# A first complete raw-Bass version of the four-stage conditional residual block: folded LoRA, two gathered token-mixing layers and paged windowed attention with cache write-back

A Trainium2 kernel in raw Bass, reviewed for correctness before it was run.

## The reference

~~~python
import numpy as np
import jax
import jax.numpy as jnp
def _softmax(x, axis=-1):
    return jax.nn.softmax(x, axis=axis)
def _gelu(x):
    return jax.nn.gelu(x, approximate=True)
def _silu(x):
    return jax.nn.silu(x)
def _sigmoid(x):
    return jax.nn.sigmoid(x)
def _layernorm(x, axis=-1, eps=1e-05):
    m = jnp.mean(x, axis=axis, keepdims=True)
    v = jnp.var(x, axis=axis, keepdims=True)
    return (x - m) / jnp.sqrt(v + eps)
def _scatter_add(tgt, idx, src, axis=0):
    return tgt.at[idx].add(src)
def _segment_sum(src, seg, n):
    return jax.ops.segment_sum(src, seg, n)
kernel_name = 'mk_cond_resid_d4_seqx_r8_0b0ad2'
def setup_inputs(seed: int=0):
    np.random.seed(seed)
    _w = jnp.asarray
    def _rec_inputs():
        import jax
        import jax.numpy as jnp
        _rk = jax.random.key(seed)
        x = -0.000125 + 0.9999 * jax.random.normal(jax.random.fold_in(_rk, 1), (32, 32, 256), jnp.float32)
        _lenS = 32 - jax.random.randint(jax.random.fold_in(_rk, 7), (32,), 0, max(1, 32 // 4) + 1, jnp.int32)
        _lenS2 = 32 - jax.random.randint(jax.random.fold_in(_rk, 8), (32,), 0, max(1, 32 // 4) + 1, jnp.int32)
        itok_B_0_3 = jax.random.randint(jax.random.fold_in(_rk, 11), (32,), 0, 4, jnp.int32)
        itok_B_0_7 = jax.random.randint(jax.random.fold_in(_rk, 12), (32,), 0, 8, jnp.int32)
        itok_B_1_198 = jax.random.randint(jax.random.fold_in(_rk, 13), (32,), 1, 199, jnp.int32)
        itok_Bx257_0_4111 = jax.random.randint(jax.random.fold_in(_rk, 14), (32, 257), 0, 514, jnp.int32)
        itok_B_37_3939 = jax.random.randint(jax.random.fold_in(_rk, 15), (32,), 37, 3940, jnp.int32)
        return (x, itok_B_0_3, itok_B_0_7, itok_B_1_198, itok_Bx257_0_4111, itok_B_37_3939)
    x, itok_B_0_3, itok_B_0_7, itok_B_1_198, itok_Bx257_0_4111, itok_B_37_3939 = _rec_inputs()
    def _L0_cond_setup():
        import jax, jax.numpy as jnp
        import numpy as np
        B, S, D_IN, D_OUT, R, E = (8, 256, 256, 256, 16, 4)
        key = jax.random.key(seed)
        ks = jax.random.split(key, 7)
        x = jax.random.normal(ks[0], (B, S, D_IN), dtype=jnp.float32)
        W_base = jax.random.normal(ks[1], (D_OUT, D_IN), dtype=jnp.float32) * 0.02
        Wt = jax.random.normal(ks[2], (D_IN, D_IN), dtype=jnp.float32) * 0.02
        A = jax.random.normal(ks[3], (E, R, D_IN), dtype=jnp.float32) * 0.02
        B_w = jax.random.normal(ks[4], (E, D_OUT, R), dtype=jnp.float32) * 0.02
        Wp = jax.random.normal(ks[5], (D_OUT, D_OUT), dtype=jnp.float32) * 0.02
        scaling = jnp.ones((E,), dtype=jnp.float32)
        adapter_idx = jax.random.randint(ks[6], (B,), 0, E)
        return {'x': x, 'W_base': W_base, 'Wt': Wt, 'A': A, 'B_w': B_w, 'Wp': Wp, 'scaling': scaling, 'adapter_idx': adapter_idx}
    _L0_cond_all = _L0_cond_setup()
    _L0_cond_in = {k: v for k, v in _L0_cond_all.items() if k in ('W_base', 'Wt', 'A', 'B_w', 'Wp', 'scaling')}
    del _L0_cond_all
    def _L1_cond_setup():
        import jax, jax.numpy as jnp
        import numpy as np
        B, C, D, T, N_SUBJECTS = (128, 32, 32, 256, 8)
        key = jax.random.key(seed)
        kx, ks, kw = jax.random.split(key, 3)
        x = jax.random.normal(kx, (B, C, T), dtype=jnp.float32)
        subjects = jax.random.randint(ks, (B,), 0, N_SUBJECTS, dtype=jnp.int64)
        weights = jax.random.normal(kw, (N_SUBJECTS, C, D), dtype=jnp.float32) * (1.0 / C ** 0.5)
        return {'x': x, 'subjects': subjects, 'weights': weights}
    _L1_cond_all = _L1_cond_setup()
    _L1_cond_in = {k: v for k, v in _L1_cond_all.items() if k in ('weights',)}
    del _L1_cond_all
    def _L2_cond_setup():
        import jax, jax.numpy as jnp
        import numpy as np
        B, C, T = (128, 32, 256)
        S, D = (200, 32)
        key = jax.random.key(seed)
        k1, k2, k3 = jax.random.split(key, 3)
        x = jax.random.normal(k1, (B, C, T), dtype=jnp.float32)
        conditions = jax.random.randint(k2, (B,), 0, S, dtype=jnp.int64)
        weights = jax.random.normal(k3, (S, C, D), dtype=jnp.float32) / jnp.sqrt(jnp.float32(C))
        return {'x': x, 'conditions': conditions, 'weights': weights}
    _L2_cond_all = _L2_cond_setup()
    _L2_cond_in = {k: v for k, v in _L2_cond_all.items() if k in ('weights',)}
    del _L2_cond_all
    def _L3_cond_setup():
        import jax, jax.numpy as jnp
        import numpy as np
        H, G, HD = (8, 4, 32)
        GSZ = H // G
        BLOCK = 16
        WINDOW = 128
        SCALE = 256.0 ** (-0.5)
        EPS = 1e-06
        THETA = 10000.0
        B, T, D = (16, 4, 256)
        NBLK = 257
        def _rms(x, scale):
            var = jnp.mean(x * x, axis=-1, keepdims=True)
            return x * jax.lax.rsqrt(var + EPS) * (1.0 + scale)
        def _rope(x, pos):
            half = HD // 2
            inv = 1.0 / THETA ** (jnp.arange(half, dtype=jnp.float32) / half)
            ang = pos[:, :, None].astype(jnp.float32) * inv
            cos = jnp.cos(ang)[:, None, :, :]
            sin = jnp.sin(ang)[:, None, :, :]
            x1, x2 = (x[..., :half], x[..., half:])
            return jnp.concatenate([x1 * cos - x2 * sin, x2 * cos + x1 * sin], axis=-1)
        key = jax.random.key(seed)
        ks = jax.random.split(key, 10)
        inv_d = 1.0 / np.sqrt(D)
        return {'x': jax.random.normal(ks[0], (B, T, D), jnp.float32), 'Wq': jax.random.normal(ks[1], (H * HD, D), jnp.float32) * inv_d, 'Wk': jax.random.normal(ks[2], (G * HD, D), jnp.float32) * inv_d, 'Wv': jax.random.normal(ks[3], (G * HD, D), jnp.float32) * inv_d, 'Wo': jax.random.normal(ks[4], (D, H * HD), jnp.float32) * inv_d, 'q_norm_scale': jax.random.normal(ks[5], (HD,), jnp.float32) * 0.02, 'k_norm_scale': jax.random.normal(ks[6], (HD,), jnp.float32) * 0.02, 'k_blocks': jax.random.normal(ks[7], (B * NBLK, G, BLOCK, HD), jnp.float32), 'v_blocks': jax.random.normal(ks[8], (B * NBLK, G, BLOCK, HD), jnp.float32), 'block_tables': jnp.arange(B * NBLK, dtype=jnp.int32).reshape(B, NBLK), 'kv_lens': jax.random.randint(ks[9], (B,), 0, 512, dtype=jnp.int32)}
    _L3_cond_all = _L3_cond_setup()
    _L3_cond_in = {k: v for k, v in _L3_cond_all.items() if k in ('Wq', 'Wk', 'Wv', 'Wo', 'q_norm_scale', 'k_norm_scale', 'k_blocks', 'v_blocks')}
    del _L3_cond_all
    return {'x': x, 'itok_B_0_3': itok_B_0_3, 'itok_B_0_7': itok_B_0_7, 'itok_B_1_198': itok_B_1_198, 'itok_Bx257_0_4111': itok_Bx257_0_4111, 'itok_B_37_3939': itok_B_37_3939, 'L0_cond_W_base': _L0_cond_in['W_base'], 'L0_cond_Wt': _L0_cond_in['Wt'], 'L0_cond_A': _L0_cond_in['A'], 'L0_cond_B_w': _L0_cond_in['B_w'], 'L0_cond_Wp': _L0_cond_in['Wp'], 'L0_cond_scaling': _L0_cond_in['scaling'], 'L1_cond_weights': _L1_cond_in['weights'], 'L2_cond_weights': _L2_cond_in['weights'], 'L3_cond_Wq': _L3_cond_in['Wq'], 'L3_cond_Wk': _L3_cond_in['Wk'], 'L3_cond_Wv': _L3_cond_in['Wv'], 'L3_cond_Wo': _L3_cond_in['Wo'], 'L3_cond_q_norm_scale': _L3_cond_in['q_norm_scale'], 'L3_cond_k_norm_scale': _L3_cond_in['k_norm_scale'], 'L3_cond_k_blocks': _L3_cond_in['k_blocks'], 'L3_cond_v_blocks': _L3_cond_in['v_blocks']}
def reference(x, itok_B_0_3, itok_B_0_7, itok_B_1_198, itok_Bx257_0_4111, itok_B_37_3939, L0_cond_W_base, L0_cond_Wt, L0_cond_A, L0_cond_B_w, L0_cond_Wp, L0_cond_scaling, L1_cond_weights, L2_cond_weights, L3_cond_Wq, L3_cond_Wk, L3_cond_Wv, L3_cond_Wo, L3_cond_q_norm_scale, L3_cond_k_norm_scale, L3_cond_k_blocks, L3_cond_v_blocks):
    import jax
    import jax.numpy as jnp
    def _L0_cond_ref(x, W_base, Wt, A, B_w, Wp, scaling, adapter_idx):
        import jax, jax.numpy as jnp
        import numpy as np
        B, S, D_IN, D_OUT, R, E = (8, 256, 256, 256, 16, 4)
        base = jnp.einsum('bsi,oi->bso', x, W_base)
        h = jnp.einsum('bsi,ji->bsj', x, Wt)
        Ab = A[adapter_idx]
        Bb = B_w[adapter_idx]
        sc = scaling[adapter_idx]
        z = jnp.einsum('bsj,brj->bsr', h, Ab)
        l = jnp.einsum('bsr,bor->bso', z, Bb)
        lora_out = jnp.einsum('bso,po->bsp', l, Wp) * sc[:, None, None]
        return base + lora_out
    def _L1_cond_ref(x, subjects, weights):
        import jax, jax.numpy as jnp
        import numpy as np
        B, C, D, T, N_SUBJECTS = (128, 32, 32, 256, 8)
        w = weights[subjects]
        out = jnp.einsum('bct,bcd->bdt', x, w)
        return out
    def _L2_cond_ref(x, conditions, weights):
        import jax, jax.numpy as jnp
        import numpy as np
        B, C, T = (128, 32, 256)
        S, D = (200, 32)
        w = weights[conditions]
        return jnp.einsum('bct,bcd->bdt', x, w)
    def _L3_cond_ref(x, Wq, Wk, Wv, Wo, q_norm_scale, k_norm_scale, k_blocks, v_blocks, block_tables, kv_lens):
        import jax, jax.numpy as jnp
        import numpy as np
        H, G, HD = (8, 4, 32)
        GSZ = H // G
        BLOCK = 16
        WINDOW = 128
        SCALE = 256.0 ** (-0.5)
        EPS = 1e-06
        THETA = 10000.0
        B, T, D = (16, 4, 256)
        NBLK = 257
        def _rms(x, scale):
            var = jnp.mean(x * x, axis=-1, keepdims=True)
            return x * jax.lax.rsqrt(var + EPS) * (1.0 + scale)
        def _rope(x, pos):
            half = HD // 2
            inv = 1.0 / THETA ** (jnp.arange(half, dtype=jnp.float32) / half)
            ang = pos[:, :, None].astype(jnp.float32) * inv
            cos = jnp.cos(ang)[:, None, :, :]
            sin = jnp.sin(ang)[:, None, :, :]
            x1, x2 = (x[..., :half], x[..., half:])
            return jnp.concatenate([x1 * cos - x2 * sin, x2 * cos + x1 * sin], axis=-1)
        Bx, Tx, _ = x.shape
        q = jnp.einsum('btd,od->bto', x, Wq).reshape(Bx, Tx, H, HD).transpose(0, 2, 1, 3)
        k = jnp.einsum('btd,od->bto', x, Wk).reshape(Bx, Tx, G, HD).transpose(0, 2, 1, 3)
        v = jnp.einsum('btd,od->bto', x, Wv).reshape(Bx, Tx, G, HD).transpose(0, 2, 1, 3)
        q = _rms(q, q_norm_scale)
        k = _rms(k, k_norm_scale)
        pos = kv_lens[:, None] + jnp.arange(Tx, dtype=jnp.int32)
        q = _rope(q, pos)
        k = _rope(k, pos)
        slot = pos // BLOCK
        off = pos % BLOCK
        blk = jnp.take_along_axis(block_tables, slot, axis=1)
        k_blocks = k_blocks.at[blk, :, off, :].set(k.transpose(0, 2, 1, 3))
        v_blocks = v_blocks.at[blk, :, off, :].set(v.transpose(0, 2, 1, 3))
        k_all = k_blocks[block_tables].transpose(0, 2, 1, 3, 4).reshape(Bx, G, -1, HD)
        v_all = v_blocks[block_tables].transpose(0, 2, 1, 3, 4).reshape(Bx, G, -1, HD)
        S = k_all.shape[2]
        qg = q.reshape(Bx, G, GSZ, Tx, HD)
        scores = jnp.einsum('bghtd,bgsd->bghts', qg, k_all) * SCALE
        kpos = jnp.arange(S, dtype=jnp.int32)
        allowed = (kpos[None, None, :] <= pos[:, :, None]) & (kpos[None, None, :] > pos[:, :, None] - WINDOW)
        scores = jnp.where(allowed[:, None, None, :, :], scores, -jnp.inf)
        p = jax.nn.softmax(scores, axis=-1)
        o = jnp.einsum('bghts,bgsd->bghtd', p, v_all).reshape(Bx, H, Tx, HD)
        o = o.transpose(0, 2, 1, 3).reshape(Bx, Tx, H * HD)
        return jnp.einsum('bto,do->btd', o, Wo)
    x = x + _L0_cond_ref(x, L0_cond_W_base, L0_cond_Wt, L0_cond_A, L0_cond_B_w, L0_cond_Wp, L0_cond_scaling, itok_B_0_3)
    x = x + _L1_cond_ref(x, itok_B_0_7, L1_cond_weights)
    x = x + _L2_cond_ref(x, itok_B_1_198, L2_cond_weights)
    x = x + _L3_cond_ref(x, L3_cond_Wq, L3_cond_Wk, L3_cond_Wv, L3_cond_Wo, L3_cond_q_norm_scale, L3_cond_k_norm_scale, L3_cond_k_blocks, L3_cond_v_blocks, itok_Bx257_0_4111, itok_B_37_3939)
    return x
_drawn_inputs = setup_inputs
def setup_inputs(seed=0):
    import zlib
    import numpy as np
    out = dict(_drawn_inputs(seed))
    spreads = {'L0_cond_scaling': (1.0, 0.6)}
    factors = {'L0_cond_Wt': 8.0,
     'L0_cond_A': 8.0,
     'L0_cond_B_w': 8.0,
     'L0_cond_Wp': 8.0,
     'L3_cond_Wk': 13.059,
     'L3_cond_q_norm_scale': 64.0,
     'L3_cond_k_norm_scale': 64.0,
     'L3_cond_k_blocks': 28.246,
     'L0_cond_W_base': 2.868,
     'L3_cond_Wq': 3.862,
     'L3_cond_v_blocks': 8.0}
    for name, (base, spread) in spreads.items():
        noise = np.random.default_rng([zlib.crc32(name.encode()), seed]).standard_normal(out[name].shape)
        drawn = base * np.exp(spread * noise) if base else spread * noise
        out[name] = jnp.asarray(drawn.astype(out[name].dtype))
    for name, factor in factors.items():
        out[name] = (out[name] * factor).astype(out[name].dtype)
    return out
~~~

## The kernel

A first version; none has passed the check yet.

The kernel runs all four residual stages in one hand-synchronised program over eight tiles of 128 tokens. The LoRA factors are pre-multiplied, and the two per-batch mixing layers become one block-diagonal matrix `M_sb` per tile. For attention, each batch gathers its 128 earlier cache rows through the block table. Rows written by any batch's new tokens, last writer winning, are replaced by a second bounds-checked gather from `new_rows`. Scores, softmax and values then run as a software pipeline over 32 batches across the tensor, scalar and vector engines.

~~~python
from contextlib import ExitStack
import concourse.bass as bass
import numpy as np
from concourse import mybir
ALU = mybir.AluOpType
ACT = mybir.ActivationFunctionType
F32 = mybir.dt.float32
BF16 = mybir.dt.bfloat16
I32 = mybir.dt.int32
U32 = mybir.dt.uint32
AX_X = mybir.AxisListType.X
B, T, D = 32, 32, 256
P = 128
BT = P // T
TILES = B // BT
TOK = B * T
C = D // P
E, R = 4, 16
ER = E * R
G, HH, HD = 4, 2, 32
HALF = HD // 2
KW = G * HD
QW = HH * KW
HEADS = G * HH + G
WINDOW = 128
BLOCK = 16
SLOTS = 257
LOOK = 12
BACK = WINDOW // BLOCK
RUNS = 3
NCOL = B + TILES
KEYS = WINDOW + T
EPS = 1e-6
SCALE = float(D) ** -0.5
MASKED = -1e30
BIAS = float(1 << 17)
NONE = float(1 << 20)
MAGIC = 12582912.0
TWO_PI = (6.28125, 0.0019350051879882812, 3.019916050561552e-07)
PI_SAFE = 3.1415925
CONST = {}
_at = 0
for _name, _n in (("ident", P), ("slot", SLOTS), ("look", LOOK), ("target", 3), ("offset", NCOL),
                  ("t", 1), ("inv", HALF), ("same", P), ("pick", 4 * TILES), ("adapter", 1),
                  ("order", RUNS * B), ("threshold", 1), ("key", WINDOW)):
    CONST[_name] = (_at, _n)
    _at += _n
CONST_W = _at
def constants():
    p = np.arange(P)
    c = np.zeros((P, CONST_W), np.float32)
    def put(name, v):
        a, n = CONST[name]
        c[:, a:a + n] = v
    put("ident", np.eye(P))
    put("slot", np.arange(SLOTS)[None])
    put("look", np.arange(LOOK)[None])
    put("target", (p // B)[:, None] + 4 * np.arange(3)[None] - BACK)
    put("offset", np.concatenate([np.repeat(p[:, None], B, 1), np.repeat(WINDOW + p[:, None] % T, TILES, 1)], 1))
    put("t", (p % T)[:, None])
    put("inv", (np.float32(1.0) / np.float32(10000.0) ** (np.arange(HALF, dtype=np.float32) / np.float32(HALF)))[None])
    put("same", ((p[:, None] % B) % BT == p[None] // T))
    rb = np.arange(4 * TILES)
    put("pick", (p[:, None] // B == rb[None] // TILES) & ((p[:, None] % B) // BT == rb[None] % TILES))
    put("adapter", (p // R)[:, None])
    i, b = np.arange(RUNS * B) // B, np.arange(RUNS * B) % B
    put("order", (T * b + BLOCK * i)[None] + BIAS)
    put("threshold", np.full((P, 1), WINDOW))
    put("key", np.arange(WINDOW)[None])
    return c
def mask_constants():
    import ml_dtypes
    t, key = np.arange(T)[:, None], np.arange(KEYS)[None]
    band = np.where((key > t) & (key <= t + WINDOW), 0.0, MASKED)
    sel = np.zeros((2, 32, B, G, T))
    sel[0] = np.eye(T)[:, None, None, :]
    sel[1] = np.eye(B)[:, :, None, None]
    return band.astype(ml_dtypes.bfloat16), sel.reshape(64, B * P).astype(ml_dtypes.bfloat16)
def free(ap, *dims):
    return bass.AP(tensor=ap.tensor, offset=ap.offset, ap=[list(ap.ap[0])] + [list(d) for d in dims])
def dram(ap, *dims):
    return bass.AP(tensor=ap.tensor, offset=ap.offset, ap=[list(d) for d in dims])
def cond_resid_kernel(nc, xT, lens, lens_tile, table, adapter_idx, w1_idx, w2_idx, WbT, Wt, AT, Bo, WpT,
                      scaling, W1T, W2, WqkvT, WoT, q_scale, k_scale, cache, const, band, select,
                      new_rows, w1_rows, w2_rows, out):
    with ExitStack() as ctx:
        def sb(name, shape, dt=F32):
            return ctx.enter_context(nc.sbuf_tensor(name, shape, dt))
        def sem(name):
            return ctx.enter_context(nc.semaphore(name))
        bank = [ctx.enter_context(nc.psum_tensor(f"bank{i}", [P, 512], F32)) for i in range(8)]
        cst = sb("cst", [P, CONST_W])
        lens_rb = sb("lens_rb", [P, 1], I32)
        lens_col = sb("lens_col", [P, NCOL], I32)
        lens_dyn = sb("lens_dyn", [64, 1], I32)
        lens_dyn_f = sb("lens_dyn_f", [64, 1])
        tab = sb("tab", [P, SLOTS], I32)
        idx1 = sb("idx1", [B, 1], I32)
        idx2 = sb("idx2", [B, 1], I32)
        idx0 = sb("idx0", [ER, B], I32)
        scal = sb("scal", [ER, 1])
        xT_sb = sb("xT_sb", [P, C, TOK])
        Wb_sb = sb("Wb_sb", [P, C, D])
        Wt_sb = sb("Wt_sb", [P, C, D])
        AT_sb = sb("AT_sb", [P, C, ER])
        Bo_sb = sb("Bo_sb", [P, C, ER])
        Wp_sb = sb("Wp_sb", [P, C, D])
        Wqkv_sb = sb("Wqkv_sb", [P, C, QW + 2 * KW])
        Wo_sb = sb("Wo_sb", [P, HH, D])
        nscale = sb("nscale", [P, 2, HD])
        maskr = sb("maskr", [P, KEYS], BF16)
        sel_sb = sb("sel_sb", [P, B, P], BF16)
        slot0 = sb("slot0", [P, 1], I32)
        target = sb("target", [P, 3])
        junk = sb("junk", [P, 3, SLOTS])
        looked = sb("looked", [P, 3])
        look_all = sb("look_all", [P, 3, P])
        look_own = sb("look_own", [P, 3, 4 * TILES])
        ones = sb("ones", [P, P])
        inblk = sb("inblk", [P, NCOL], I32)
        place = sb("place", [P, NCOL], I32)
        slot_of = sb("slot_of", [P, NCOL], I32)
        off_of = sb("off_of", [P, NCOL], I32)
        hit = sb("hit", [P, LOOK, NCOL])
        block_of = sb("block_of", [P, NCOL])
        row_of = sb("row_of", [P, NCOL])
        hist_idx = sb("hist_idx", [P, B], I32)
        run_lo = sb("run_lo", [P, RUNS, B])
        run_hi = sb("run_hi", [P, RUNS, B])
        run_shift = sb("run_shift", [P, RUNS, B])
        above = sb("above", [P, 8, RUNS * B])
        match = sb("match", [P, 8, RUNS * B])
        best = sb("best", [P, NCOL])
        nobody = sb("nobody", [P, NCOL])
        patch_idx = sb("patch_idx", [P, NCOL], I32)
        pos = sb("pos", [P, TILES])
        ang = sb("ang", [P, TILES, 2, HALF])
        turns = sb("turns", [P, TILES, 2, HALF])
        cossin = sb("cossin", [P, TILES, 2, HALF])
        plus1 = sb("plus1", [P, 2, HD])
        cross1 = sb("cross1", [P, 2, HD])
        rot_same = sb("rot_same", [P, TILES, 2, HD])
        rot_cross = sb("rot_cross", [P, TILES, 2, HD])
        mask0 = sb("mask0", [ER, B])
        AW_sb = sb("AW_sb", [P, C, ER])
        C_sb = sb("C_sb", [ER, D])
        zm = sb("zm", [ER, TOK])
        w1_sb = sb("w1_sb", [B, T * T])
        w2_sb = sb("w2_sb", [B, T * T])
        bd1 = sb("bd1", [P, TILES, P])
        bd2 = sb("bd2", [P, TILES, P])
        M_sb = sb("M_sb", [P, TILES, P])
        x1 = sb("x1", [P, TILES, D])
        x3T = sb("x3T", [P, 2, C, P])
        qkv = sb("qkv", [P, TILES, QW + 2 * KW])
        sq = sb("sq", [P, 2, HEADS * HD])
        ssum = sb("ssum", [P, 2, HEADS])
        root = sb("root", [P, 2, HEADS])
        rnorm = sb("rnorm", [P, TILES, HEADS])
        kn = sb("kn", [P, G, HD])
        ks_ = sb("ks_", [P, G, HD])
        kc = sb("kc", [P, G, HD])
        qn = sb("qn", [P, HH * G, HD])
        qs_ = sb("qs_", [P, HH * G, HD])
        qc = sb("qc", [P, HH * G, HD])
        hist = sb("hist", [P, B, 2 * KW])
        KT = sb("KT", [P, 2, BT, KEYS])
        qbd = sb("qbd", [P, 2, HH * BT, G, T])
        Vbd = sb("Vbd", [P, 2, BT, KW])
        negmax = sb("negmax", [P, 4, HH])
        psum_ = sb("psum_", [P, 4, HH])
        rsum = sb("rsum", [P, 4, HH])
        Pr = sb("Pr", [P, 8, HH, KEYS])
        Pn = sb("Pn", [P, 2, HH, BT, T])
        PT = sb("PT", [P, 8, HH, P])
        PTn = sb("PTn", [P, 2, HH, P])
        oT = sb("oT", [P, 2, HH, BT, T])
        res = sb("res", [P, 2, D])
        def cv(name, rows=slice(0, P)):
            a, n = CONST[name]
            return cst[rows, a:a + n]
        s_rb, s_tab, s_cst, s_lens, s_i1, s_i2 = map(sem, ("s_rb", "s_tab", "s_cst", "s_lens", "s_i1", "s_i2"))
        s_x, s_wb, s_low, s_ad, s_ns, s_qkvw, s_wo, s_mask = map(sem, (
            "s_x", "s_wb", "s_low", "s_ad", "s_ns", "s_qkvw", "s_wo", "s_mask"))
        s_w1g, s_w2g, s_w1d, s_w2d, s_bd1, s_bd2 = map(sem, ("s_w1g", "s_w2g", "s_w1d", "s_w2d", "s_bd1", "s_bd2"))
        s_hist, s_new = sem("s_hist"), sem("s_new")
        s_patch = [sem(f"s_patch{g}") for g in range(TILES)]
        s_out = [sem(f"s_out{g}") for g in range(2)]
        z_bd, z_misc = sem("z_bd"), sem("z_misc")
        v_chain = sem("v_chain")
        v_look, v_idx, v_patch, v_wb, v_zm, v_B2, v_M, v_ang, v_ss, v_rot, v_dyn = map(sem, (
            "v_look", "v_idx", "v_patch", "v_wb", "v_zm", "v_B2", "v_M", "v_ang", "v_ss", "v_rot", "v_dyn"))
        v_k, v_q, v_max, v_norm, v_kn, v_qbd, v_vbd, v_ptn, v_o = map(sem, (
            "v_k", "v_q", "v_max", "v_norm", "v_kn", "v_qbd", "v_vbd", "v_ptn", "v_o"))
        a_AW, a_C, a_x1, a_x3T, a_qkv, a_sq, a_root, a_sin, a_exp, a_kt, a_pt, a_res = map(sem, (
            "a_AW", "a_C", "a_x1", "a_x3T", "a_qkv", "a_sq", "a_root", "a_sin", "a_exp", "a_kt", "a_pt", "a_res"))
        p_look, p_AW, p_C, p_z, p_x1, p_M, p_x3T, p_qkv = map(sem, (
            "p_look", "p_AW", "p_C", "p_z", "p_x1", "p_M", "p_x3T", "p_qkv"))
        p_kt, p_kq, p_s, p_pt, p_ptn, p_o, p_res = map(sem, ("p_kt", "p_kq", "p_s", "p_pt", "p_ptn", "p_o", "p_res"))
        looked_ps = bank[0][:, 0:LOOK * NCOL].rearrange("p (j n) -> p j n", j=LOOK)
        AW_ps = bank[1][:, 0:C * ER].rearrange("p (c n) -> p c n", c=C)
        C_ps = bank[2][0:ER, 0:D]
        z_ps = [bank[3], bank[4]]
        x1_ps = [bank[5][:, 0:D], bank[6][:, 0:D], bank[7][:, 0:D]]
        M_ps = [bank[1][:, :].rearrange("p (i n) -> p i n", i=4), bank[2][:, :].rearrange("p (i n) -> p i n", i=4)]
        x3T_ps = [bank[3][:, 0:D].rearrange("p (c n) -> p c n", c=C), bank[4][:, 0:D].rearrange("p (c n) -> p c n", c=C)]
        qkv_ps = [bank[5], bank[6], bank[7]]
        S_ps = [bank[i][:, 0:HH * KEYS].rearrange("p (h k) -> p h k", h=HH) for i in (0, 1)]
        KT_ps = bank[2][:, :].rearrange("p (b k) -> p b k", b=BT)
        PT_ps = [bank[i][:, 0:HH * P].rearrange("p (h k) -> p h k", h=HH) for i in (3, 4)]
        KTn_ps = bank[5][:, 0:P]
        qT_ps = bank[5][:, P:P + HH * P].rearrange("p (h k) -> p h k", h=HH)
        PTn_ps = bank[5][:, 0:HH * P].rearrange("p (h k) -> p h k", h=HH)
        O_ps = bank[6][:, 0:BT * HH * T].rearrange("p (b h t) -> p b h t", b=BT, h=HH)
        res_ps = bank[7][:, 0:D]
        block = ctx.enter_context(nc.Block())
        @block.sync
        def _(sp):
            sp.dma_start(lens_rb[:], dram(lens, (0, P // B), (1, B), (1, 1))).then_inc(s_rb, 16)
            sp.dma_start(tab[:], dram(table, (0, P // B), (SLOTS, B), (1, SLOTS))).then_inc(s_tab, 16)
            sp.dma_start(idx1[:], w1_idx).then_inc(s_i1, 16)
            sp.dma_start(idx2[:], w2_idx).then_inc(s_i2, 16)
            sp.dma_start(Wt_sb[:], Wt.rearrange("(c p) n -> p c n", p=P)).then_inc(s_low, 16)
            sp.dma_start(AT_sb[:], AT.rearrange("(c p) n -> p c n", p=P)).then_inc(s_low, 16)
            sp.dma_start(xT_sb[:], xT.rearrange("(c p) n -> p c n", p=P)).then_inc(s_x, 16)
            sp.dma_start(Wqkv_sb[:], WqkvT.rearrange("(c p) n -> p c n", p=P)).then_inc(s_qkvw, 16)
            for got, gathered, rows, wrote, bd, done in ((s_w1g, w1_sb, w1_rows, s_w1d, bd1, s_bd1),
                                                         (s_w2g, w2_sb, w2_rows, s_w2d, bd2, s_bd2)):
                sp.wait_ge(got, 16)
                sp.dma_start(rows, gathered[:]).then_inc(wrote, 16)
            sp.wait_ge(z_bd, 2)
            for rows, wrote, bd, done in ((w1_rows, s_w1d, bd1, s_bd1), (w2_rows, s_w2d, bd2, s_bd2)):
                sp.wait_ge(wrote, 16)
                for j in range(BT):
                    src = rows.rearrange("(n j) (k c) -> j k n c", j=BT, k=T)[j]
                    sp.dma_start(bd[T * j:T * j + T, :, T * j:T * j + T], src).then_inc(done, 16)
            for i in range(TILES):
                sp.wait_ge(v_k, i + 1)
                sp.wait_ge(a_qkv, i + 1)
                sp.dma_start(new_rows[P * i:P * i + P, :], qkv[:, i, QW:]).then_inc(s_new, 16)
            for i in range(TILES):
                sp.wait_ge(a_res, i + 1)
                sp.dma_start(out[P * i:P * i + P, :], res[:, i % 2, :]).then_inc(s_out[i % 2], 16)
            sp.wait_ge(s_out[0], 16 * (TILES // 2))
            sp.wait_ge(s_out[1], 16 * (TILES // 2))
        @block.gpsimd
        def _(pool):
            nc.gpsimd.memset(bd1[:], 0.0).then_inc(z_bd, 1)
            nc.gpsimd.memset(bd2[:], 0.0).then_inc(z_bd, 1)
            pool.wait_ge(s_i1, 16)
            nc.gpsimd.indirect_dma_start(w1_sb[:], None, W1T, bass.IndirectOffsetOnAxis(ap=idx1[:].bitcast(U32), axis=0)).then_inc(s_w1g, 16)
            pool.wait_ge(s_i2, 16)
            nc.gpsimd.indirect_dma_start(w2_sb[:], None, W2, bass.IndirectOffsetOnAxis(ap=idx2[:].bitcast(U32), axis=0)).then_inc(s_w2g, 16)
            pool.wait_ge(z_bd, 2)
            nc.gpsimd.memset(sel_sb[64:P, :, :].bitcast(F32), 0.0).then_inc(z_misc, 1)
            pool.wait_ge(z_misc, 1)
            nc.gpsimd.memset(maskr[:].bitcast(F32), 0.0).then_inc(z_misc, 1)
            nc.gpsimd.memset(qbd[:], 0.0).then_inc(z_misc, 1)
            nc.gpsimd.memset(Vbd[:], 0.0).then_inc(z_misc, 1)
            pool.wait_ge(v_idx, 1)
            for b in range(B):
                nc.gpsimd.indirect_dma_start(
                    hist[:, b, :], None, cache,
                    bass.IndirectOffsetOnAxis(ap=hist_idx[:, b:b + 1].bitcast(U32), axis=0)).then_inc(s_hist, 16)
            pool.wait_ge(v_patch, 1)
            pool.wait_ge(s_new, 16 * TILES)
            pool.wait_ge(s_hist, 16 * B)
            for i in range(TILES):
                nc.gpsimd.indirect_dma_start(
                    qkv[:, i, QW:], None, new_rows,
                    bass.IndirectOffsetOnAxis(ap=patch_idx[:, B + i:B + i + 1].bitcast(U32), axis=0),
                    bounds_check=TOK - 1, oob_is_err=False).then_inc(s_patch[i], 16)
                for b in range(BT * i, BT * i + BT):
                    nc.gpsimd.indirect_dma_start(
                        hist[:, b, :], None, new_rows,
                        bass.IndirectOffsetOnAxis(ap=patch_idx[:, b:b + 1].bitcast(U32), axis=0),
                        bounds_check=TOK - 1, oob_is_err=False).then_inc(s_patch[i], 16)
        PATCHED = 16 * (BT + 1)
        @block.scalar
        def _(act):
            act.dma_start(cst[:], const).then_inc(s_cst, 16)
            act.dma_start(lens_col[:, 0:B], dram(lens, (0, P), (1, B))).then_inc(s_lens, 16)
            act.dma_start(lens_col[:, B:NCOL], dram(lens_tile, (TILES, BT), (0, T), (1, TILES))).then_inc(s_lens, 16)
            act.dma_start(Bo_sb[:], Bo.rearrange("(c p) n -> p c n", p=P)).then_inc(s_low, 16)
            act.dma_start(Wp_sb[:], WpT.rearrange("(c p) n -> p c n", p=P)).then_inc(s_low, 16)
            act.dma_start(Wb_sb[:], WbT.rearrange("(c p) n -> p c n", p=P)).then_inc(s_wb, 16)
            act.dma_start(idx0[:], dram(adapter_idx, (0, ER), (1, B))).then_inc(s_ad, 16)
            act.dma_start(scal[:], dram(scaling, (1, E), (0, R), (1, 1))).then_inc(s_ad, 16)
            act.dma_start(nscale[:, 0, :], dram(q_scale, (0, P), (1, HD))).then_inc(s_ns, 16)
            act.dma_start(nscale[:, 1, :], dram(k_scale, (0, P), (1, HD))).then_inc(s_ns, 16)
            act.dma_start(lens_dyn[32:64, :], dram(lens, (1, B), (1, 1))).then_inc(s_mask, 16)
            act.wait_ge(z_misc, 4)
            act.dma_start(sel_sb[0:64, :, :], select.rearrange("p (b n) -> p b n", b=B)).then_inc(s_mask, 16)
            act.dma_start(maskr[0:T, :], band).then_inc(s_mask, 16)
            act.dma_start(Wo_sb[:], WoT.rearrange("(h p) n -> p h n", p=P)).then_inc(s_wo, 16)
            act.wait_ge(p_AW, 1)
            nc.scalar.copy(AW_sb[:], AW_ps).then_inc(a_AW, 1)
            act.wait_ge(p_C, 1)
            nc.scalar.copy(C_sb[:], C_ps).then_inc(a_C, 1)
            for i in range(TILES):
                act.wait_ge(p_x1, i + 1)
                nc.scalar.copy(x1[:, i, :], x1_ps[i % 3]).then_inc(a_x1, 1)
            act.wait_ge(v_ang, 1)
            nc.scalar.activation(cossin[:], ang[:], ACT.Sin).then_inc(a_sin, 1)
            def squares(i):
                act.wait_ge(a_qkv, i + 1)
                if i >= 2:
                    act.wait_ge(v_ss, i - 1)
                nc.scalar.activation(sq[:, i % 2, :], qkv[:, i, 0:HEADS * HD], ACT.Square).then_inc(a_sq, 1)
            def roots(i):
                act.wait_ge(v_ss, i + 1)
                nc.scalar.activation(root[:, i % 2, :], ssum[:, i % 2, :], ACT.Sqrt).then_inc(a_root, 1)
            for i in range(TILES + 1):
                if i < TILES:
                    act.wait_ge(p_x3T, i + 1)
                    if i >= 2:
                        act.wait_ge(p_qkv, i - 1)
                    nc.scalar.copy(x3T[:, i % 2, :, :], x3T_ps[i % 2]).then_inc(a_x3T, 1)
                if i >= 1:
                    act.wait_ge(p_qkv, i)
                    nc.scalar.copy(qkv[:, i - 1, :], qkv_ps[(i - 1) % 3][:, :]).then_inc(a_qkv, 1)
                    squares(i - 1)
                    roots(i - 1)
            def kt_out(g):
                act.wait_ge(p_kt, g + 1)
                if g >= 2:
                    act.wait_ge(p_s, BT * (g - 1))
                nc.scalar.copy(KT[:, g % 2, :, 0:WINDOW], KT_ps).then_inc(a_kt, 1)
            def exps(n):
                act.wait_ge(v_max, n + 1)
                if n >= 8:
                    act.wait_ge(p_pt, n - 7)
                for h in range(HH):
                    nc.scalar.activation(Pr[:, n % 8, h, :], S_ps[n % 2][:, h, :], ACT.Exp, bias=negmax[:, n % 4, h:h + 1],
                                         accum_out=psum_[:, n % 4, h:h + 1]).then_inc(a_exp, 1)
            def pt_out(n):
                act.wait_ge(p_pt, n + 1)
                if n >= 8:
                    act.wait_ge(p_o, n - 7)
                nc.scalar.copy(PT[:, n % 8, :, :], PT_ps[n % 2]).then_inc(a_pt, 1)
            def res_out(g):
                act.wait_ge(p_res, g + 1)
                if g >= 2:
                    act.wait_ge(s_out[g % 2], 16 * (g // 2))
                nc.scalar.copy(res[:, g % 2, :], res_ps).then_inc(a_res, 1)
            kt_out(0)
            for n in range(B + 7):
                if n < B:
                    exps(n)
                if 2 <= n < B + 2:
                    pt_out(n - 2)
                if n % BT == 2:
                    if n // BT + 1 < TILES:
                        kt_out(n // BT + 1)
                    if n >= 10:
                        res_out((n - 10) // BT)
        @block.vector
        def _(dve):
            count = [0]
            def link(ins):
                count[0] += 1
                ins.then_inc(v_chain, 1)
                dve.wait_ge(v_chain, count[0])
            link(nc.vector.memset(ones[:], 1.0))
            dve.wait_ge(s_rb, 16)
            link(nc.vector.tensor_single_scalar(slot0[:], lens_rb[:], 4, ALU.arith_shift_right))
            dve.wait_ge(s_cst, 16)
            link(nc.vector.tensor_scalar(target[:], cv("target"), slot0[:, 0:1], None, ALU.add))
            dve.wait_ge(s_tab, 16)
            for m in range(3):
                last = nc.vector.scalar_tensor_tensor(out=junk[:, m, :], in0=cv("slot"), scalar=target[:, m:m + 1],
                                                      in1=tab[:], op0=ALU.is_equal, op1=ALU.mult,
                                                      accum_out=looked[:, m:m + 1])
                link(last)
            nc.vector.tensor_tensor(look_all[:], free(cv("ident"), (0, 3), (1, P)), free(looked[:], (1, 3), (0, P)),
                                    ALU.mult).then_inc(v_look, 1)
            nc.vector.tensor_tensor(look_own[:], free(cv("pick"), (0, 3), (1, 4 * TILES)),
                                    free(looked[:], (1, 3), (0, 4 * TILES)), ALU.mult).then_inc(v_look, 1)
            dve.wait_ge(s_lens, 32)
            link(nc.vector.tensor_single_scalar(inblk[:], lens_col[:], BLOCK - 1, ALU.bitwise_and))
            link(nc.vector.tensor_tensor(place[:], inblk[:], cv("offset"), ALU.add))
            nc.vector.tensor_single_scalar(slot_of[:], place[:], 4, ALU.arith_shift_right)
            link(nc.vector.tensor_single_scalar(off_of[:], place[:], BLOCK - 1, ALU.bitwise_and))
            link(nc.vector.tensor_tensor(hit[:], free(cv("look"), (1, LOOK), (0, NCOL)),
                                         free(slot_of[:], (0, LOOK), (1, NCOL)), ALU.is_equal))
            dve.wait_ge(p_look, 1)
            link(nc.vector.tensor_tensor(hit[:], hit[:], looked_ps, ALU.mult))
            link(nc.vector.tensor_reduce(block_of[:], hit[:].rearrange("p j n -> p n j"), AX_X, ALU.add))
            link(nc.vector.scalar_tensor_tensor(out=row_of[:], in0=block_of[:], scalar=float(BLOCK), in1=off_of[:],
                                                op0=ALU.mult, op1=ALU.add))
            nc.vector.tensor_copy(hist_idx[:], row_of[:, 0:B]).then_inc(v_idx, 1)
            dve.wait_ge(s_wb, 16)
            for c in range(C):
                w = Wb_sb[:, c, P * c:P * c + P]
                nc.vector.tensor_tensor(w, w, cv("ident"), ALU.add).then_inc(v_wb, 1)
            dve.wait_ge(s_ad, 32)
            link(nc.vector.tensor_scalar(mask0[:], idx0[:], cv("adapter", slice(0, ER)), scal[:, 0:1], ALU.is_equal, ALU.mult))
            for h in range(2):
                dve.wait_ge(p_z, h + 1)
                nc.vector.tensor_tensor(zm[:, 512 * h:512 * h + 512].rearrange("p (b t) -> p b t", t=T),
                                        z_ps[h][0:ER, :].rearrange("p (b t) -> p b t", t=T),
                                        free(mask0[:, 16 * h:16 * h + 16], (1, 16), (0, T)), ALU.mult).then_inc(v_zm, 1)
            own = looked_ps[:, BACK:BACK + RUNS, 0:B]
            link(nc.vector.tensor_scalar(run_lo[:], own, float(BLOCK), None, ALU.mult))
            link(nc.vector.tensor_scalar(run_hi[:], run_lo[:], float(BLOCK), None, ALU.add))
            link(nc.vector.scalar_tensor_tensor(out=run_shift[:].rearrange("p i b -> p (i b)"),
                                                in0=run_lo[:].rearrange("p i b -> p (i b)"), scalar=-1.0,
                                                in1=cv("order"), op0=ALU.mult, op1=ALU.add))
            link(nc.vector.tensor_tensor(run_shift[:], run_shift[:], free(inblk[:, 0:B], (0, RUNS), (1, B)), ALU.subtract))
            link(nc.vector.tensor_tensor(run_hi[:, 2, :], run_lo[:, 2, :], inblk[:, 0:B], ALU.add))
            link(nc.vector.tensor_tensor(run_lo[:, 0, :], run_lo[:, 0, :], inblk[:, 0:B], ALU.add))
            link(nc.vector.tensor_scalar(pos[:], lens_col[:, B:NCOL], cv("t"), None, ALU.add))
            link(nc.vector.tensor_tensor(ang[:], free(pos[:], (1, TILES), (0, 2), (0, HALF)),
                                         free(cv("inv"), (0, TILES), (0, 2), (1, HALF)), ALU.mult))
            nc.vector.tensor_scalar(turns[:, :, 0, :], ang[:, :, 0, :], 1.0 / (2.0 * np.pi), 0.25, ALU.mult, ALU.add)
            link(nc.vector.tensor_scalar(turns[:, :, 1, :], ang[:, :, 1, :], 1.0 / (2.0 * np.pi), None, ALU.mult))
            link(nc.vector.tensor_scalar(turns[:], turns[:], MAGIC, MAGIC, ALU.add, ALU.subtract))
            flat = "p n s d -> p (n s d)"
            for part in TWO_PI:
                link(nc.vector.scalar_tensor_tensor(out=ang[:].rearrange(flat), in0=turns[:].rearrange(flat), scalar=-part,
                                                    in1=ang[:].rearrange(flat), op0=ALU.mult, op1=ALU.add))
            link(nc.vector.tensor_scalar(ang[:, :, 0, :], ang[:, :, 0, :], float(np.pi / 2), None, ALU.add))
            nc.vector.tensor_scalar(ang[:], ang[:], PI_SAFE, -PI_SAFE, ALU.min, ALU.max).then_inc(v_ang, 1)
            dve.wait_ge(s_bd2, 16 * BT)
            nc.vector.tensor_tensor(bd2[:], bd2[:], free(cv("ident"), (0, TILES), (1, P)), ALU.add).then_inc(v_B2, 1)
            for h in range(2):
                dve.wait_ge(p_M, h + 1)
                nc.vector.tensor_tensor(M_sb[:, 4 * h:4 * h + 4, :], M_ps[h], bd2[:, 4 * h:4 * h + 4, :],
                                        ALU.add).then_inc(v_M, 1)
            dve.wait_ge(s_ns, 32)
            nc.vector.tensor_scalar(plus1[:, 0, :], nscale[:, 0, :], 1.0, SCALE, ALU.add, ALU.mult)
            link(nc.vector.tensor_scalar(plus1[:, 1, :], nscale[:, 1, :], 1.0, None, ALU.add))
            nc.vector.tensor_copy(cross1[:, :, 0:HALF], plus1[:, :, 0:HALF])
            link(nc.vector.tensor_scalar(cross1[:, :, HALF:HD], plus1[:, :, HALF:HD], -1.0, None, ALU.mult))
            dve.wait_ge(a_sin, 1)
            for w in range(2):
                for table, scale, fn in ((rot_same, plus1, 0), (rot_cross, cross1, 1)):
                    last = nc.vector.tensor_tensor(free(table[:, 0, w, :], (2 * HD, TILES), (HALF, 2), (1, HALF)),
                                                   free(cossin[:, 0, fn, :], (2 * HALF, TILES), (0, 2), (1, HALF)),
                                                   free(scale[:, w, :], (0, TILES), (HALF, 2), (1, HALF)), ALU.mult)
            link(last)
            dve.wait_ge(s_mask, 48)
            link(nc.vector.tensor_scalar(lens_dyn_f[32:64, :], lens_dyn[32:64, :], -1.0, float(WINDOW), ALU.mult, ALU.add))
            nc.vector.tensor_scalar(maskr[32:64, 0:WINDOW], cv("key", slice(32, 64)), lens_dyn_f[32:64, 0:1], MASKED,
                                    ALU.is_lt, ALU.mult).then_inc(v_dyn, 1)
            def writers(cols):
                n = len(cols)
                for s, c in enumerate(cols):
                    last = nc.vector.scalar_tensor_tensor(
                        out=above[:, s, :], in0=run_lo[:].rearrange("p i b -> p (i b)"), scalar=row_of[:, c:c + 1],
                        in1=run_shift[:].rearrange("p i b -> p (i b)"), op0=ALU.is_le, op1=ALU.mult)
                link(last)
                for s, c in enumerate(cols):
                    last = nc.vector.scalar_tensor_tensor(
                        out=match[:, s, :], in0=run_hi[:].rearrange("p i b -> p (i b)"), scalar=row_of[:, c:c + 1],
                        in1=above[:, s, :], op0=ALU.is_gt, op1=ALU.mult)
                link(last)
                link(nc.vector.tensor_reduce(best[:, cols[0]:cols[0] + n], match[:, 0:n, :], AX_X, ALU.max))
            def keys(i):
                dve.wait_ge(a_sq, i + 1)
                if i >= 2:
                    dve.wait_ge(a_root, i - 1)
                link(nc.vector.tensor_reduce(ssum[:, i % 2, :], sq[:, i % 2, :].rearrange("p (h d) -> p h d", d=HD), AX_X, ALU.add))
                nc.vector.tensor_scalar(ssum[:, i % 2, :], ssum[:, i % 2, :], 1.0 / HD, EPS, ALU.mult, ALU.add).then_inc(v_ss, 1)
                dve.wait_ge(a_root, i + 1)
                link(nc.vector.reciprocal(rnorm[:, i, :], root[:, i % 2, :]))
                k = qkv[:, i, QW:QW + KW].rearrange("p (g d) -> p g d", d=HD)
                link(nc.vector.tensor_tensor(kn[:], k, free(rnorm[:, i, HH * G:HEADS], (1, G), (0, HD)), ALU.mult))
                nc.vector.tensor_tensor(ks_[:], kn[:], free(rot_same[:, i, 1, :], (0, G), (1, HD)), ALU.mult)
                link(nc.vector.tensor_tensor(kc[:], kn[:], free(rot_cross[:, i, 1, :], (0, G), (1, HD)), ALU.mult))
                link(nc.vector.tensor_tensor(k[:, :, 0:HALF], ks_[:, :, 0:HALF], kc[:, :, HALF:HD], ALU.add))
                nc.vector.tensor_tensor(k[:, :, HALF:HD], ks_[:, :, HALF:HD], kc[:, :, 0:HALF], ALU.add).then_inc(v_k, 1)
            groups = [list(range(s, min(s + 5, NCOL))) for s in range(0, NCOL, 5)]
            for i in range(TILES):
                keys(i)
                writers(groups[i])
            link(nc.vector.tensor_single_scalar(nobody[:], best[:], 0.0, ALU.is_equal))
            link(nc.vector.scalar_tensor_tensor(out=nobody[:], in0=nobody[:], scalar=NONE, in1=row_of[:], op0=ALU.mult, op1=ALU.add))
            link(nc.vector.tensor_tensor(best[:], best[:], nobody[:], ALU.add))
            nc.vector.tensor_scalar(patch_idx[:], best[:], -BIAS, None, ALU.add).then_inc(v_patch, 1)
            def queries(i, step):
                q = qkv[:, i, 0:QW].rearrange("p (h d) -> p h d", d=HD)
                if step == 0:
                    link(nc.vector.tensor_tensor(qn[:], q, free(rnorm[:, i, 0:HH * G], (1, HH * G), (0, HD)), ALU.mult))
                if step == 1:
                    link(nc.vector.tensor_tensor(qs_[:], qn[:], free(rot_same[:, i, 0, :], (0, HH * G), (1, HD)), ALU.mult))
                if step == 2:
                    link(nc.vector.tensor_tensor(qc[:], qn[:], free(rot_cross[:, i, 0, :], (0, HH * G), (1, HD)), ALU.mult))
                if step == 3:
                    link(nc.vector.tensor_tensor(q[:, :, 0:HALF], qs_[:, :, 0:HALF], qc[:, :, HALF:HD], ALU.add))
                    nc.vector.tensor_tensor(q[:, :, HALF:HD], qs_[:, :, HALF:HD], qc[:, :, 0:HALF], ALU.add).then_inc(v_q, 1)
            def kq_out(g):
                dve.wait_ge(p_kq, g + 1)
                if g >= 2:
                    dve.wait_ge(p_s, BT * (g - 1))
                nc.vector.tensor_copy(KT[:, g % 2, :, WINDOW:KEYS], KTn_ps.rearrange("p (b t) -> p b t", b=BT)).then_inc(v_kn, 1)
                if g == 0:
                    dve.wait_ge(z_misc, 4)
                for j in range(G):
                    rows = slice(HD * j, HD * j + HD)
                    last = nc.vector.tensor_copy(qbd[rows, g % 2, :, j, :],
                                                 bank[5][rows, P:P + HH * P].rearrange("p (n t) -> p n t", t=T))
                last.then_inc(v_qbd, 1)
            def max_of(n):
                dve.wait_ge(p_s, n + 1)
                if n >= 4:
                    dve.wait_ge(a_exp, HH * (n - 3))
                nc.vector.tensor_reduce(negmax[:, n % 4, :], S_ps[n % 2], AX_X, ALU.max, negate=True).then_inc(v_max, 1)
            def normed(n):
                dve.wait_ge(a_exp, HH * (n + 1))
                link(nc.vector.reciprocal(rsum[:, n % 4, :], psum_[:, n % 4, :]))
                if n % BT == 0 and n >= 2 * BT:
                    dve.wait_ge(p_ptn, n // BT - 1)
                for h in range(HH):
                    nc.vector.tensor_scalar(Pr[:, n % 8, h, 0:WINDOW], Pr[:, n % 8, h, 0:WINDOW], rsum[:, n % 4, h:h + 1],
                                            None, ALU.mult)
                nc.vector.tensor_tensor(Pn[:, n // BT % 2, :, n % BT, :], Pr[:, n % 8, :, WINDOW:KEYS],
                                        free(rsum[:, n % 4, :], (1, HH), (0, T)), ALU.mult).then_inc(v_norm, 1)
            def values_apart(g):
                dve.wait_ge(s_patch[g], PATCHED)
                if g >= 2:
                    dve.wait_ge(p_o, BT * (g - 1))
                for j in range(BT):
                    rows = slice(T * j, T * j + T)
                    last = nc.vector.tensor_copy(Vbd[rows, g % 2, j, :], qkv[rows, g, QW + KW:])
                last.then_inc(v_vbd, 1)
            def ptn_out(g):
                dve.wait_ge(p_ptn, g + 1)
                if g >= 2:
                    dve.wait_ge(p_o, BT * (g - 1))
                nc.vector.tensor_copy(PTn[:, g % 2, :, :], PTn_ps).then_inc(v_ptn, 1)
            def o_out(g):
                dve.wait_ge(p_o, BT * (g + 1))
                if g >= 2:
                    dve.wait_ge(p_res, g - 1)
                nc.vector.tensor_copy(oT[:, g % 2, :, :, :].rearrange("p h b t -> p b h t"), O_ps).then_inc(v_o, 1)
            for i in range(2):
                for step in range(4):
                    queries(i, step)
            kq_out(0)
            for n in range(B + 7):
                g, k = divmod(n, BT)
                if n < B:
                    max_of(n)
                if 1 <= n < B + 1:
                    normed(n - 1)
                if g + 2 < TILES:
                    queries(g + 2, k)
                if k == 0 and g < TILES:
                    values_apart(g)
                if k == 2 and g + 1 < TILES:
                    kq_out(g + 1)
                if k == 1 and 1 <= g <= TILES:
                    ptn_out(g - 1)
                if k == 1 and n >= 9:
                    o_out((n - 9) // BT)
        @block.tensor
        def _(pe):
            pe.wait_ge(s_low, 64)
            for c in range(C):
                for j in range(C):
                    last = nc.tensor.matmul(AW_ps[:, c, :], Wt_sb[:, j, P * c:P * c + P], AT_sb[:, j, :],
                                            start=(j == 0), stop=(j == C - 1))
            last.then_inc(p_AW, 1)
            for j in range(C):
                last = nc.tensor.matmul(C_ps, Bo_sb[:, j, :], Wp_sb[:, j, :], start=(j == 0), stop=(j == C - 1))
            last.then_inc(p_C, 1)
            pe.wait_ge(v_look, 2)
            nc.tensor.matmul(looked_ps[:, :, 0:B], ones[:], look_all[:].rearrange("p m (r b) -> p (m r) b", b=B),
                             start=True, stop=True)
            nc.tensor.matmul(looked_ps[:, :, B:NCOL], cv("same"), look_own[:].rearrange("p m (r n) -> p (m r) n", n=TILES),
                             start=True, stop=True).then_inc(p_look, 1)
            pe.wait_ge(s_x, 16)
            pe.wait_ge(a_AW, 1)
            for h in range(2):
                for c in range(C):
                    last = nc.tensor.matmul(z_ps[h][0:ER, :], AW_sb[:, c, :], xT_sb[:, c, 512 * h:512 * h + 512],
                                            start=(c == 0), stop=(c == C - 1))
                last.then_inc(p_z, 1)
            pe.wait_ge(v_wb, C)
            pe.wait_ge(a_C, 1)
            for i in range(TILES):
                rows = slice(P * i, P * i + P)
                if i >= 3:
                    pe.wait_ge(a_x1, i - 2)
                for c in range(C):
                    nc.tensor.matmul(x1_ps[i % 3], xT_sb[:, c, rows], Wb_sb[:, c, :], start=(c == 0), stop=False)
                pe.wait_ge(v_zm, i // 4 + 1)
                nc.tensor.matmul(x1_ps[i % 3], zm[:, rows], C_sb[:], start=False, stop=True).then_inc(p_x1, 1)
            pe.wait_ge(s_bd1, 16 * BT)
            pe.wait_ge(v_B2, 1)
            for i in range(TILES):
                last = nc.tensor.matmul(M_ps[i // 4][:, i % 4, :], bd1[:, i, :], bd2[:, i, :], start=True, stop=True)
                if i % 4 == 3:
                    last.then_inc(p_M, 1)
            def mix(i):
                pe.wait_ge(v_M, i // 4 + 1)
                pe.wait_ge(a_x1, i + 1)
                if i >= 2:
                    pe.wait_ge(a_x3T, i - 1)
                if i == 0:
                    pe.wait_ge(v_zm, 2)
                for c in range(C):
                    last = nc.tensor.matmul(x3T_ps[i % 2][:, c, :], x1[:, i, P * c:P * c + P], M_sb[:, i, :],
                                            start=True, stop=True)
                last.then_inc(p_x3T, 1)
            pe.wait_ge(s_qkvw, 16)
            mix(0)
            for i in range(TILES):
                if i + 1 < TILES:
                    mix(i + 1)
                pe.wait_ge(a_x3T, i + 1)
                if i >= 3:
                    pe.wait_ge(a_qkv, i - 2)
                elif i == 0:
                    pe.wait_ge(a_x1, TILES)
                for c in range(C):
                    last = nc.tensor.matmul(qkv_ps[i % 3][:, :], x3T[:, i % 2, c, :], Wqkv_sb[:, c, :],
                                            start=(c == 0), stop=(c == C - 1))
                last.then_inc(p_qkv, 1)
            def kq_in(g):
                pe.wait_ge(s_patch[g], PATCHED)
                if g >= 1:
                    pe.wait_ge(a_kt, g)
                for j in range(BT):
                    last = nc.tensor.transpose(KT_ps[:, j, :], hist[:, BT * g + j, 0:KW], cv("ident"))
                last.then_inc(p_kt, 1)
                if g >= 2:
                    pe.wait_ge(v_ptn, g - 1)
                if g == 0:
                    pe.wait_ge(a_qkv, TILES)
                pe.wait_ge(v_q, g + 1)
                nc.tensor.transpose(KTn_ps, qkv[:, g, QW:QW + KW], cv("ident"))
                for h in range(HH):
                    last = nc.tensor.transpose(qT_ps[:, h, :], qkv[:, g, KW * h:KW * h + KW], cv("ident"))
                last.then_inc(p_kq, 1)
            def scores(n):
                g, j = divmod(n, BT)
                if j == 0:
                    pe.wait_ge(a_kt, g + 1)
                    pe.wait_ge(v_kn, g + 1)
                    pe.wait_ge(v_qbd, g + 1)
                if n == 0:
                    pe.wait_ge(v_dyn, 1)
                if n >= 2:
                    pe.wait_ge(a_exp, HH * (n - 1))
                for h in range(HH):
                    nc.tensor.matmul(S_ps[n % 2][:, h, :], sel_sb[:, n, :], maskr[:], start=True, stop=False)
                    last = nc.tensor.matmul(S_ps[n % 2][:, h, :], qbd[:, g % 2, BT * h + j, :, :].rearrange("p g t -> p (g t)"),
                                            KT[:, g % 2, j, :], start=False, stop=True)
                last.then_inc(p_s, 1)
            def probs_in(n):
                pe.wait_ge(v_norm, n + 1)
                if n >= 2:
                    pe.wait_ge(a_pt, n - 1)
                for h in range(HH):
                    last = nc.tensor.transpose(PT_ps[n % 2][:, h, :], Pr[:, n % 8, h, 0:WINDOW], cv("ident"))
                last.then_inc(p_pt, 1)
            def probs_new_in(g):
                if g + 1 < TILES:
                    pe.wait_ge(v_qbd, g + 2)
                for h in range(HH):
                    last = nc.tensor.transpose(PTn_ps[:, h, :], Pn[:, g % 2, h, :, :].rearrange("p b t -> p (b t)"), cv("ident"))
                last.then_inc(p_ptn, 1)
            def values(n):
                g, j = divmod(n, BT)
                pe.wait_ge(a_pt, n + 1)
                if j == 0:
                    pe.wait_ge(v_ptn, g + 1)
                    pe.wait_ge(v_vbd, g + 1)
                    if g >= 1:
                        pe.wait_ge(v_o, g)
                for k in range(G):
                    rows = slice(HD * k, HD * k + HD)
                    cols = slice(T * k, T * k + T)
                    nc.tensor.matmul(O_ps[rows, j], hist[:, n, KW + HD * k:KW + HD * k + HD], PT[:, n % 8, :, cols],
                                     start=True, stop=False)
                    last = nc.tensor.matmul(O_ps[rows, j], Vbd[:, g % 2, j, rows], PTn[:, g % 2, :, cols],
                                            start=False, stop=True)
                last.then_inc(p_o, 1)
            def rows_out(g):
                if g >= 1:
                    pe.wait_ge(a_res, g)
                nc.tensor.matmul(res_ps, M_sb[:, g, :], x1[:, g, :], start=True, stop=False)
                pe.wait_ge(v_o, g + 1)
                for h in range(HH):
                    last = nc.tensor.matmul(res_ps, oT[:, g % 2, h, :, :].rearrange("p b t -> p (b t)"), Wo_sb[:, h, :],
                                            start=False, stop=(h == HH - 1))
                last.then_inc(p_res, 1)
            kq_in(0)
            pe.wait_ge(s_wo, 16)
            for n in range(B + 7):
                g, k = divmod(n, BT)
                if n < B:
                    scores(n)
                if 2 <= n < B + 2:
                    probs_in(n - 2)
                if k == 2 and g + 1 < TILES:
                    kq_in(g + 1)
                if k == 1 and 1 <= g <= TILES:
                    probs_new_in(g - 1)
                if 6 <= n < B + 6:
                    values(n - 6)
                if k == 2 and n >= 10:
                    rows_out((n - 10) // BT)
def kernel(**inputs):
    import concourse.bacc as bacc
    from concourse.bass_utils import run_bass_kernel_spmd
    a = {k: np.asarray(v) for k, v in inputs.items()}
    lens = a["itok_B_37_3939"]
    def heads_last(w):
        return w.reshape(G, HH, HD, D).transpose(3, 1, 0, 2).reshape(D, QW)
    def by_position(blocks):
        return blocks.transpose(0, 2, 1, 3).reshape(-1, KW)
    band, select = mask_constants()
    arrays = {
        "xT": a["x"].reshape(TOK, D).T,
        "lens": lens,
        "lens_tile": lens.reshape(TILES, BT).T,
        "table": a["itok_Bx257_0_4111"],
        "adapter_idx": a["itok_B_0_3"],
        "w1_idx": a["itok_B_0_7"].reshape(B, 1),
        "w2_idx": a["itok_B_1_198"].reshape(B, 1),
        "WbT": a["L0_cond_W_base"].T,
        "Wt": a["L0_cond_Wt"],
        "AT": a["L0_cond_A"].reshape(ER, D).T,
        "Bo": a["L0_cond_B_w"].transpose(1, 0, 2).reshape(D, ER),
        "WpT": a["L0_cond_Wp"].T,
        "scaling": a["L0_cond_scaling"],
        "W1T": a["L1_cond_weights"].transpose(0, 2, 1).reshape(-1, T * T),
        "W2": a["L2_cond_weights"].reshape(-1, T * T),
        "WqkvT": np.concatenate([heads_last(a["L3_cond_Wq"]), a["L3_cond_Wk"].T, a["L3_cond_Wv"].T], axis=1),
        "WoT": a["L3_cond_Wo"].reshape(D, G, HH, HD).transpose(2, 1, 3, 0).reshape(D, D),
        "q_scale": a["L3_cond_q_norm_scale"],
        "k_scale": a["L3_cond_k_norm_scale"],
        "cache": np.concatenate([by_position(a["L3_cond_k_blocks"]), by_position(a["L3_cond_v_blocks"])], axis=1),
        "const": constants(),
        "band": band,
        "select": select,
    }
    arrays = {k: np.ascontiguousarray(v) for k, v in arrays.items()}
    nc = bacc.Bacc("TRN2", target_bir_lowering=False, num_devices=1)
    args = [nc.dram_tensor(k, v.shape, mybir.dt.from_np(v.dtype), kind="ExternalInput").ap() for k, v in arrays.items()]
    for name, shape in (("new_rows", [TOK, 2 * KW]), ("w1_rows", [B, T * T]), ("w2_rows", [B, T * T])):
        args.append(nc.dram_tensor(name, shape, F32, kind="Internal").ap())
    args.append(nc.dram_tensor("out", [TOK, D], F32, kind="ExternalOutput").ap())
    cond_resid_kernel(nc, *args)
    got = run_bass_kernel_spmd(nc, [arrays], core_ids=[0])
    return got.results[0]["out"].reshape(B, T, D)
~~~

## The check

The check is the build for the chip, then a run in the instruction-level simulator with its race detector on. The run must end, and the outputs must be finite and agree with the reference within bounds. The ways it can end:

A. it passes
B. a data race: two accesses to the same memory (SBUF, PSUM or DRAM) that nothing orders, a PSUM bank conflict among them
C. a semaphore race: a wait that different increments can meet, or an increment or clear that is not ordered with a wait and can change what the wait sees
D. deadlock or hang: instructions wait on each other for ever, whether the build finds the cycle, the simulator stops, or the run times out
E. NaN or inf turns up in an output or on the way
F. wrong values: finite, but they differ from the reference by more than the check allows
G. a read of memory that was never written or still holds another tile's data, or an access out of bounds
H. the build refuses the kernel: no space, an operand or instruction that the hardware rules do not allow, or a check of the builder such as low-precision accumulation
I. the chip stops the program with an error

## The review, before the run

**PSUM reuse.** All eight banks are allocated and every bank is reused.
- Bank 0: the last vector read of `looked_ps` precedes `v_kn` and `v_qbd`, which `scores(0)` waits for.
- Banks 1 and 2: the `AW_ps` and `C_ps` reads are closed by `a_AW` and `a_C`, and the `M_ps` reads by `v_M`. `KT_ps` is guarded by `pe.wait_ge(a_kt, g)`.
- Banks 3 and 4: `mix(0)` waits for `v_zm` 2. `x3T_ps` and `PT_ps` alternate behind `a_x3T` and `a_pt`.
- Bank 5 is shared by `KTn_ps`, `qT_ps` and `PTn_ps`. `probs_new_in(g)` waits for `v_qbd` g+2, and `kq_in(g)` waits for `v_ptn` g-1. For the last tile, `values(24)` at n=30 has already waited for `v_ptn` 7 before the write at n=33.
- Banks 6 and 7: `a_qkv` 8 comes first, then `v_o` and `a_res`.
- No two accumulation groups are open at once in one bank, so a `start=True` cannot cut off a live sum.

**Deadlock.** The tightest place is `values_apart(g)` at vector trip n=4g. It waits for `p_o` 4(g-1), which `values(4g-5)` raises at tensor trip 4g+1. That trip needs `v_norm` 4g, and `normed(4g-1)` runs before `values_apart` in the same vector trip. It also needs `a_exp` 8g and `a_pt` 4g-4, both raised by earlier trips. It is a stall and not a cycle. `o_out(g)` at 4g+9 and `rows_out(g)` at 4g+10 also resolve. The setup chain from Pool through `z_misc` 4 to ACT is acyclic.

**Counts.**
- `s_low` 64, `s_mask` 48, `s_lens` 32, `s_hist` 512 and `s_new` 128 are all waited at their totals.
- `PATCHED` is 16·5, for one tile patch and four history patches.
- `s_out` alternates by parity. Only one new DMA is outstanding on each when ACT waits.

**Buffers in flight.**
- `Pr` (8 deep) is released by `p_pt` n-7 and `PT` by `p_o` n-7.
- `KT` and `qbd` are released by `p_s` 4(g-1), `Vbd` and `PTn` by `p_o`, and `Pn` by `p_ptn`.
- `negmax` is protected by `a_exp`. `psum_` is protected by the vector order ahead of `v_max`.
- Same-engine vector read-after-write goes through `link`. The `bd2` re-read is ordered through `p_M`.

**Uninitialised reads.** `qbd`, `Vbd`, `maskr`, `sel_sb[64:P]` and the off-diagonals of `bd1`/`bd2` are memset before partial writes. Both `looked_ps` matmuls together cover all 480 columns. Skipped patch indices leave the gathered `hist` data in place.

**Indices.**
- History row p is position L-128+p, with slot j at most 8. New tokens reach j=10, below `LOOK`=12.
- Negative slots give block 0 and are masked by `lens_dyn_f`.
- `run_shift` is formed before `run_lo[0]` moves. `best` becomes BIAS+new, or NONE+row, which lands at 917504 or above and beyond `TOK - 1`. All values stay below 2^24 and are exact.

**Layouts.** `M = (I+w1)(I+w2)`, `heads_last`, the `Wo` row order (h, g, d), the rope signs and the band `key > t` and `key <= t + 128` all agree with the reference.

**Numerics.** Masks are finite (-1e30, at worst about -2e30). Every query keeps its own key. Angles are reduced in three parts and clamped below pi.

**Space.** SBUF adds up to about 197 KB per partition. The Trainium skill's SBUF page gives about 208 KiB usable on trn2.

**Least trusted.** These are forms the builder could refuse:
- the 32-row outputs `O_ps[rows, j]`, which reach partition 96 (the skill's TensorE page lists 96 as a legal tile column);
- the int32 pointer scalar `slot0[:, 0:1]` (the skill's page on DVE scalar operands allows it);
- `accum_out` on `scalar_tensor_tensor`, which must sum;
- DMAs whose source is `[4,32,n]` and whose destination is `[128,n]`.

No line shown contradicts any of them.

A 0.53, B 0.10, C 0.03, D 0.04, E 0.02, F 0.08, G 0.03, H 0.16, I 0.01

Forecast: A

## The result

The version passed the check.

## Why

No run with a part left out is shown, so the explanation comes from tracing the code. The slips named below were not run.

**Bank 5.** It serves `KTn_ps` and `qT_ps`, then `PTn_ps`.
- `kq_in(g+1)` is called at trip 4g+2, after `probs_new_in(g-1)` at 4g+1. Its `pe.wait_ge(v_ptn, g - 1)` therefore asks for tile g-1's copy.
- In the other direction, `pe.wait_ge(v_qbd, g + 2)` in `probs_new_in(g)` asks that `kq_out` of the next tile has read the bank before the `PTn_ps` write. `scores(4g+4)`, one trip earlier in tensor order, has already waited for the same count.
- For tile 7 that wait is skipped. `scores(28)`, earlier in tensor order, has already waited for `v_qbd` 8, and `values(24)` for `v_ptn` 7.
- With the `v_ptn` wait in `kq_in` one lower, the tensor engine could write a bank the vector engine is still reading, a race. The `v_qbd` wait in `probs_new_in` could be lowered without that effect, because `scores` already covers it.

**The vector stall at `values_apart(g)`.** In vector order, `max_of(4g)` and `normed(4g-1)` stand before it in the same trip.
- It waits for `p_o` 4(g-1), raised by `values(4g-5)` at tensor trip 4g+1.
- That trip needs `v_norm` 4g, which `normed(4g-1)` raises just before the stall.
- Moving `values_apart` ahead of `normed` in the trip would leave the two engines waiting on each other.

**Rings.** `Pr` has eight slots. `exps(n)` waits for `p_pt` n-7, which `probs_in(n-8)` raises, and this is exactly the slot's last reader. `negmax` has four, guarded by `a_exp` HH(n-3). `psum_` is safe because `normed(n-4)` runs before `max_of(n)`, whose `v_max` releases the exponentials.

**Cache replacement.** Pool waits for `s_new` 128 and `s_hist` 512, both full totals, before any patch gather. Readers wait for `PATCHED` = 16·5. A smaller `s_hist` wait would leave a patch and an original gather unordered on the same rows.

**Last writer.** `run_shift` holds the `order` constant, which already carries BIAS, minus the block's first row and minus `inblk`.
- For a fixed `row_of`, adding the row gives BIAS plus the new token's index, so the maximum picks the latest token.
- A match is at least 131072 - 8223 (block 513, `inblk` 15), so zero means no writer. `NONE` then puts the index at 917504 or more, beyond `TOK - 1`.
- Building `run_shift` after `run_lo[0]` had moved would subtract `inblk` twice and shift the first-run indices by it, wherever it is not zero.

**Sums across batches.** `PTn` carries the new-key probabilities of all four batches of a tile. `Vbd` is zero outside batch j's rows, so the others contribute zero. This needs finite `Pn` in all four places. `probs_new_in(g-1)` has it, because `probs_in(4g-1)` waits for `v_norm` 4g earlier in the trip.

**Operand rules.** Vector instructions with two SBUF inputs start both in one quadrant. The pointer scalar `lens_dyn_f[32:64]` and the tensor `cv("key", slice(32, 64))` both start at partition 32. Each vector instruction has at most one PSUM tensor input.

The pass settles that the build, the ordering and the values hold together for the inputs used. It does not settle which waits are redundant, how near the outputs lie to the bounds, or the speed.

## On a chip

The accuracy of `ACT.Exp`, `ACT.Sin` and `ACT.Sqrt` on silicon stays open, as do DMA and engine timings unlike the simulator's. This rests on the code's use of those functions and of hand-placed semaphores; nothing shown ran on a chip.

## The review in hindsight

The forecast was right. A step that held up was the deadlock trace. It put `normed(4g-1)` ahead of `values_apart(g)` in the same vector trip and followed the wait to `values(4g-5)` at tensor trip 4g+1, which turned the most suspicious wait into a stall. The bank-by-bank list did the same for reuse of PSUM.

Three gaps are real, though none changed the outcome. For bank 5 the review closed the last tile only through `v_ptn` 7. The other previous use, `qT_ps` of tile 7, is closed by `scores(28)` waiting for `v_qbd` 8, and this was not said, although `if g + 1 < TILES` drops the explicit wait there.

The quadrant rule for vector instructions with two SBUF inputs was not checked.

The layouts were passed in one sentence without working, and the line on `best` does not show why the maximum selects the last writer.

## What to carry to other kernels

When a PSUM bank has several users in a pipeline, list each handover in both directions. Work out separately the last trip, where a guard on the tile count drops a wait. For a wait that points at a later trip of another engine, check what stands before it in its own engine's order before calling it a deadlock. When several DMAs can be outstanding together on one semaphore, wait for their full total.
